# A change to a kernel

A Trainium2 kernel in raw Bass. Each change is traced through the code before it is run; then its result is given, and at the end why.

## The inputs

From the reference program:

~~~python
kernel_name = 'mk_vit_tower_postln_d1_tok_img256_r4_67c5bc'
~~~

The reference program's inputs, by name, type and shape:

~~~text
x: float32 [64, 64, 64, 64]
L0_tok_ln_q_w: float32 [64]
L0_tok_ln_q_b: float32 [64]
L0_tok_Wq: float32 [64, 64]
L0_tok_ln_kv_w: float32 [64]
L0_tok_ln_kv_b: float32 [64]
L0_tok_Wkv: float32 [128, 64]
L0_tok_proj_w: float32 [64, 64]
L0_tok_proj_b: float32 [64]
L0_attn_a: float32 [64]
L0_attn_W_B: float32 [64, 64]
L0_attn_b_B: float32 [64]
L0_attn_W_C: float32 [64, 64]
L0_attn_b_C: float32 [64]
L0_attn_W_D: float32 [64, 64]
L0_attn_b_D: float32 [64]
L0_ffn_sW1: float32 [64, 64]
L0_ffn_sb1: float32 [64]
L0_ffn_sW2: float32 [64, 128]
L0_ffn_sb2: float32 [128]
L0_ffn_sW3: float32 [128, 64]
L0_ffn_sb3: float32 [64]
L0_ffn_eW1: float32 [4, 64, 128]
L0_ffn_eb1: float32 [4, 128]
L0_ffn_eW2: float32 [4, 128, 64]
L0_ffn_eb2: float32 [4, 64]
L0_ffn_eW3: float32 [4, 64, 64]
L0_ffn_eb3: float32 [4, 64]
L0_ffn_gW: float32 [64, 4]
L0_ffn_gb: float32 [4]
~~~

## The kernel

This version passes the check below. Parts that the changes do not touch are left out, as marked.

~~~python
from contextlib import ExitStack
import numpy as np
import concourse.bass as bass
from concourse import mybir
ALU = mybir.AluOpType
ACT = mybir.ActivationFunctionType
AX = mybir.AxisListType
F32 = mybir.dt.float32
P = 128
B, C, H, W = 64, 64, 64, 64
S = 4
N_PIX = S * S
HEADS = 8
D = C // HEADS
HW = (H // S) * (W // S)
PAIRS = B // 2
UNITS = PAIRS
PX = H * W // 2
PT = HW // 2
CH = 512
NJ = PX // CH
E = 4
NF = 4
DT = 1.0 / HW
L = 16
NCK = HW // L
EPS = 1e-5
ITERS = PAIRS // 2
G = 2 * HW // P
K_ONES, K_CEN, K_EYE, K_IND, K_AVG, K_PATCH, K_UP, K_EPS, K_END = 0, 128, 256, 384, 448, 512, 576, 592, 593
V_LNQW, V_LNQB, V_LNKW, V_LNKB, V_PROJB, V_A, V_BB, V_BC, V_BD, N_VEC = range(10)
T_RAW, T_PROJ, T_VEC, T_END = 0, 384, 512, 512 + N_VEC
R_SSM, R_EW1, R_SW1, R_SW2, R_SW3, R_EW2, R_EW3, R_GW, R_B3, R_GB, R_EB, R_END = (
# ... lines 34 to 42 stand in the diff
    k[:, K_ONES:K_CEN] = blocks
    k[:, K_CEN:K_EYE] = np.eye(P) - blocks
    k[:, K_EYE:K_IND] = np.eye(P)
    for b in range(2):
        for p in range(P):
            k[p, K_IND + 32 * b + 16 * b + p // D] = 1.0
            at = K_AVG + 32 * b + 16 * b + HEADS * (p // C)
            k[p, at:at + HEADS] = 1.0 / C
    for p in range(P):
        for b in range(2):
            k[p, K_PATCH + 32 * b + 16 * b + (p % W) // S] = 1.0
    for e in range(E):
        for f in range(E):
            k[:, K_UP + E * e + f] = float(f >= e)
    k[:, K_EPS] = EPS
    return k
def build(nc, t):
    ctx = ExitStack()
    with ctx:
        def sb(name, *shape):
            return ctx.enter_context(nc.sbuf_tensor("sb_" + name, list(shape), F32))
        def sem(name):
            return ctx.enter_context(nc.semaphore(name))
        banks = [ctx.enter_context(nc.psum_tensor(f"bank{i}", [P, CH], F32)) for i in range(8)]
        arena = sb("arena", P, NF * 2 * PX)
        hT = sb("hT", P, PAIRS * HW)
# ... lines 69 to 71 left out
        prodv = sb("prodv", P, 8, CH)
# ... lines 73 to 79 left out
        vstat = sb("vstat", P, CH)
        rstd = sb("rstd", P, CH)
        score = sb("score", P, CH)
        wgt = sb("wgt", P, CH)
# ... lines 84 to 88 left out
        wT = sb("wT", P, 2, CH)
# ... lines 90 to 97 left out
        sv = sb("sv", P, N_SV)
        cz = sb("cz", P, L + 1, 2)
        cv = sb("cv", P, L + 1, 2)
# ... lines 101 to 105 left out
        wssm = rest_w[:, R_SSM:R_EW1].rearrange("p (a n) -> p a n", a=3)
# ... lines 107 to 128 left out
        x = arena[:, :].rearrange("p (m b n) -> p m b n", m=NF, b=2)
# ... lines 130 to 158 left out
        rstd_ready = sem("rstd_ready")
        bias_term_mm = sem("bias_term_mm")
        bias_term_ready = sem("bias_term_ready")
        keys_mm = sem("keys_mm")
        keys_times_q = sem("keys_times_q")
        scores_mm = sem("scores_mm")
        scores_scaled = sem("scores_scaled")
        scores_biased = sem("scores_biased")
        score_max_ready = sem("score_max_ready")
        score_max_spread = sem("score_max_spread")
        scores_shifted = sem("scores_shifted")
        scores_exp = sem("scores_exp")
        exp_summed = sem("exp_summed")
        sum_inverted = sem("sum_inverted")
        inverse_sum_ready = sem("inverse_sum_ready")
        weights_raw = sem("weights_raw")
        weights_ready = sem("weights_ready")
        weights_turned = sem("weights_turned")
        weights_copied = sem("weights_copied")
        values_mm = sem("values_mm")
        values_weighted = sem("values_weighted")
        aggregate_mm = sem("aggregate_mm")
        aggregate_copied = sem("aggregate_copied")
        aggregate_turned = sem("aggregate_turned")
        aggregate_ready = sem("aggregate_ready")
        projected_mm = sem("projected_mm")
# ... lines 185 to 193 stand in the diff
        residual_ready = sem("residual_ready")
        centred_mm = sem("centred_mm")
        centred_squared = sem("centred_squared")
        norm_variance_mm = sem("norm_variance_mm")
        norm_log_ready = sem("norm_log_ready")
        norm_rstd_ready = sem("norm_rstd_ready")
        normed_ready = sem("normed_ready")
        logits_mm = sem("logits_mm")
        logits_biased = sem("logits_biased")
        logits_max = sem("logits_max")
        logits_shifted = sem("logits_shifted")
        logits_exp = sem("logits_exp")
        logits_sum = sem("logits_sum")
        logits_inverse = sem("logits_inverse")
        gates_ready = sem("gates_ready")
        gates_compared = sem("gates_compared")
        ties_found = sem("ties_found")
        ties_counted = sem("ties_counted")
        wins_ready = sem("wins_ready")
        rank_ready = sem("rank_ready")
        gate_max = sem("gate_max")
        gates_shifted = sem("gates_shifted")
        gates_exp = sem("gates_exp")
        picked = sem("picked")
        picked_sum = sem("picked_sum")
# ... lines 219 to 239 left out
        def count(value):
            return max(value, 0) if isinstance(value, int) else value
        def pipeline(eng, step, total):
# ... lines 243 to 245 left out
            with eng.Fori(1, (total - tail) // NF) as k:
# ... lines 247 to 250 left out
        ring = banks[0:3]
        bank_s, bank_sq, bank_mu, bank_ag, bank_t = banks[3:8]
        RING_K, RING_P, RING_V = 1, 9, 10
        mix = arena[:, :]
        pos = [0]
        def cut(n):
            a = mix[:, pos[0]:pos[0] + n]
            pos[0] += n
            return a
        h2 = cut(2 * CH).rearrange("p (i n) -> p i n", i=2)
        sq3 = cut(CH)
        ln3 = cut(CH)
        h1s = cut(CH)
        h1e = cut(8 * CH).rearrange("p (m e n) -> p m e n", m=2, e=E)
        h2s = cut(2 * CH).rearrange("p (m n) -> p m n", m=2)
        h2e = cut(4 * CH).rearrange("p (m q n) -> p m q n", m=2, q=2)
        eprod = cut(2 * CH).rearrange("p (r n) -> p r n", r=2)
        esum2 = cut(CH).rearrange("p (r m e c) -> p r m e c", r=2, m=2, e=2)
        gsum = cut(CH)
        ysb = cut(CH)
        ycen = cut(CH)
        ysq = cut(CH)
        out_t = cut(2 * CH).rearrange("p (i a n) -> p i a n", i=2, a=2)
        lg = cut(32)
        lgx = cut(32)
        gat = cut(32)
        pick = cut(32)
        wmoe = cut(32)
        l8 = cut(8 * 8).rearrange("p (a n) -> p a n", a=8)
        y8 = cut(8 * 4).rearrange("p (a n) -> p a n", a=4)
# ... lines 281 to 298 stand in the diff
        bank_o = banks[6:8]
        def mixture(eng, step):
            for i in range(2):
                step(i, i)
            with eng.Fori(1, ITERS // 2 - 1) as k:
                for p in range(2):
                    step(2 * k + p, p)
            for i in range(ITERS - 2, ITERS):
                step(i, i % 2)
        def fixed(j):
            return min(2 * j + 3, 2 * L)
        block = ctx.enter_context(nc.Block())
        @block.sync
        def _(sp):
            def load(u, m):
                sp.wait_ge(values_mm, count((u - NF) * 8 + 8))
                half = m % 2
                for b in range(2):
                    src = t["x"][(u - half) + b]
                    sp.dma_start(x[:, m, b, :], src[:, half * PX:(half + 1) * PX]).then_inc(x_in[m], 16)
            sp.dma_start(tok_w[:, :], t["tok_w"]).then_inc(tok_in, 16)
            load(0, 0)
            sp.dma_start(const[:, :], t["const"]).then_inc(const_in, 16)
            for u in range(1, NF):
                load(u, u)
            sp.dma_start(rest_w[:, :], t["rest_w"]).then_inc(rest_in, 16)
            with sp.Fori(1, UNITS // NF) as k:
# ... lines 326 to 334 left out
            with sp.Fori(0, ITERS // 2) as k:
# ... lines 336 to 340 left out
        def _(pool):
            def patch_sums(u, m):
# ... lines 343 to 346 left out
                for i in range(2):
                    pool.tensor_tensor(out[i], rows[:, :, 2 * i], rows[:, :, 2 * i + 1], ALU.add).then_inc(row_pairs_added, 1)
                pool.wait_ge(row_pairs_added, 2 * u + 2)
                pool.tensor_tensor(rows2[:, 0, :], rows2[:, 0, :], rows2[:, 1, :], ALU.add).then_inc(rows_added, 1)
# ... lines 351 to 353 left out
                pool.tensor_tensor(two, four[:, :, 0:2], four[:, :, 2:4], ALU.add).then_inc(half_rows_added, 1)
                pool.wait_ge(half_rows_added, u + 1)
                pool.wait_ge(mean_taken, 2 * u)
                pool.tensor_tensor(sum16[:, :], two[:, :, 0], two[:, :, 1], ALU.add).then_inc(patch_summed, 1)
            def softmax(u):
# ... lines 359 to 364 left out
                pool.tensor_tensor(sc, sc, spread(cbias), ALU.add).then_inc(scores_biased, 1)
                pool.wait_ge(score_max_spread, u + 1)
                pool.tensor_tensor(sc, sc, spread(smxs), ALU.subtract).then_inc(scores_shifted, 1)
                pool.wait_ge(scores_exp, u + 1)
                pool.wait_ge(weights_turned, u)
                pool.tensor_tensor(wgt[:, :], score[:, :], rstd[:, :], ALU.mult).then_inc(weights_raw, 1)
                pool.wait_ge(weights_raw, u + 1)
                pool.wait_ge(inverse_sum_ready, u + 1)
                pool.tensor_tensor(wg, wg, spread(srz), ALU.mult).then_inc(weights_ready, 1)
# ... lines 374 to 376 left out
            def step(n, m):
                if not isinstance(n, int) or n + 2 < UNITS:
                    patch_sums(n + 2, (m + 2) % NF)
                if not isinstance(n, int) or n + 1 < UNITS:
                    softmax(n + 1)
            pipeline(pool, step, UNITS)
            def combine(i):
                for g in range(G):
                    pool.wait_ge(experts_weighted, G * i + g + 1)
                    pool.wait_ge(gated_summed, count(G * i + g - 1))
                    pr = eprod[:, g % 2, :].rearrange("p (m e c) -> p m e c", m=2, e=E)
                    half = esum2[:, g % 2]
                    pool.tensor_tensor(half, pr[:, :, 0:2], pr[:, :, 2:4], ALU.add).then_inc(half_summed, 1)
# ... lines 390 to 392 left out
                    pool.tensor_tensor(gsum[:, g * P:(g + 1) * P].rearrange("p (m c) -> p m c", m=2),
                                       half[:, :, 0], half[:, :, 1], ALU.add).then_inc(gated_summed, 1)
            def rows(a):
                return a.rearrange("p (n c) -> p n c", c=C)
            def finish(i, p):
                pool.wait_ge(mean_ready, i + 1)
                pool.tensor_tensor(rows(ycen), rows(ysb), y8[:, 1, :][:, :, None].to_broadcast([P, 8, C]),
                                   ALU.subtract).then_inc(out_centred, 1)
                pool.wait_ge(out_rstd_ready, i + 1)
                pool.wait_ge(stored[p], count((i - p) * (STORE // 2)))
                pool.tensor_tensor(out_t[:, p].rearrange("p a (n c) -> p (a n) c", c=C), rows(ycen),
                                   y8[:, 3, :][:, :, None].to_broadcast([P, 8, C]),
                                   ALU.mult).then_inc(out_ready, 1)
            def mstep(i, p):
                if not isinstance(i, int) or i >= 1:
# ... lines 408 to 412 left out
        def _(act):
            act.preload_act_table_set("natural_log_exp_and_others")
            act.wait_ge(setup_mm, 1)
            act.activation(wqkv[:, :, :].rearrange("p a n -> p (a n)"), banks[0][:, 0:3 * P], ACT.Copy).then_inc(weights_centred, 1)
# ... lines 417 to 420 left out
            def q_rstd(u):
# ... lines 422 to 425 left out
                act.activation(qstat[:, :], qstat[:, :], ACT.Ln, bias=eps).then_inc(q_log_ready, 1)
# ... lines 427 to 429 left out
            def query(u, m):
                act.wait_ge(q_scaled, u + 1)
                act.wait_ge(bias_term_mm, count(u - 1))
                act.wait_ge(keys_times_q, count(8 * u - 8))
                act.activation(qbuf[:, m % 2].rearrange("p b n t -> p (b n) t"),
                               qraw[:, :, None].to_broadcast([P, 2 * PT, S]), ACT.Identity,
                               scale=float(C) ** -0.5, bias=bqkv[:, 0:1]).then_inc(q_ready, 1)
# ... lines 437 to 450 left out
            def pixel_rstd(u):
                act.wait_ge(variance_ready, u + 1)
                act.activation(vstat[:, :], vstat[:, :], ACT.Ln, bias=eps).then_inc(log_ready, 1)
# ... lines 454 to 459 left out
            def copy_w(u, m):
                act.wait_ge(weights_turned, u + 1)
                act.wait_ge(values_weighted, count(8 * u - 8))
# ... lines 463 to 486 left out
            expo(0)
            pixel_mean(1)
            def step(n, m):
                nxt = not isinstance(n, int) or n + 1 < UNITS
                nxt2 = not isinstance(n, int) or n + 2 < UNITS
                prev = not isinstance(n, int) or n >= 1
                if nxt:
                    score_bias(n + 1)
                if prev:
                    copy_agg(n - 1)
                    copy_turned(n - 1)
                if nxt:
                    pixel_rstd(n + 1)
                if nxt2:
                    squares(n + 2, (m + 2) % NF, 0)
                copy_w(n, m)
                if nxt2:
                    squares(n + 2, (m + 2) % NF, 1)
                    take_means(n + 2, (m + 2) % NF)
                    q_rstd(n + 2)
                    query(n + 2, m)
                if nxt:
                    expo(n + 1)
                if nxt2:
                    pixel_mean(n + 2)
            pipeline(act, step, UNITS)
# ... lines 513 to 532 stand in the diff
                act.wait_ge(norm_variance_mm, i)
                act.activation(sq3, bank_cen[:, :], ACT.Square).then_inc(centred_squared, 1)
            def norm_rstd(i):
                act.wait_ge(norm_variance_mm, i + 1)
                act.wait_ge(normed_ready, i)
                act.activation(ln3, bank_var[:, :], ACT.Ln, bias=eps).then_inc(norm_log_ready, 1)
                act.wait_ge(norm_log_ready, i + 1)
                act.activation(ln3, ln3, ACT.Exp, scale=-0.5).then_inc(norm_rstd_ready, 1)
            def relu(i, k):
                act.wait_ge(hidden_mm, 15 * i + k + 1)
                if k == 0:
                    dst, bias = h1s, ebias[:, 6:7]
                elif k < 9:
                    dst, bias = h1e[:, (k - 1) // E, (k - 1) % E], ebias[:, (k - 1) % E:(k - 1) % E + 1]
                elif k < 11:
                    dst, bias = h2s[:, k - 9], ebias[:, 7:8]
                else:
                    dst, bias = h2e[:, (k - 11) // 2, (k - 11) % 2], ebias[:, 4 + (k - 11) % 2:5 + (k - 11) % 2]
                act.activation(dst, ring[k % 3][:, :], ACT.Relu, bias=bias).then_inc(hidden_ready, 1)
            def out_sq(i):
                act.wait_ge(out_centred, i + 1)
                act.wait_ge(out_square_sum, i)
                act.activation(ysq, ycen, ACT.Square).then_inc(out_squared, 1)
            def out_rstd(i):
                act.wait_ge(out_square_sum, i + 1)
                act.activation(y8[:, 2, :], y8[:, 2, :], ACT.Ln, scale=1.0 / C, bias=eps).then_inc(out_log_ready, 1)
# ... lines 559 to 563 left out
            def mstep(i, p):
                nxt = not isinstance(i, int) or i + 1 < ITERS
                prev = not isinstance(i, int) or i >= 1
# ... lines 567 to 595 left out
        def _(pe):
            pe.wait_ge(const_in, 16)
            pe.wait_ge(weights_scaled, 3)
            pe.matmul(banks[0][:, 0:3 * P], centre, scaled[:, :],
                      start=True, stop=True).then_inc(setup_mm, 1)
            pe.matmul(banks[1][:, 0:1], raw[:, 0 * P:1 * P], vec(V_LNQB), start=True, stop=True)
            pe.matmul(banks[1][:, 1:2], raw[:, 1 * P:2 * P], vec(V_LNKB), start=True, stop=True)
            pe.matmul(banks[1][:, 2:3], raw[:, 2 * P:3 * P], vec(V_LNKB), start=True, stop=True).then_inc(setup_mm, 1)
            pe.wait_ge(weights_scaled, 4)
            pe.matmul(banks[2][:, 0:1], projw[:, :], bqkv[:, 2:3], start=True, stop=True).then_inc(setup_mm, 1)
# ... lines 606 to 614 left out
            def head_sums(bank, what, b, src):
                for j in range(NJ):
                    mm = pe.matmul(bank[32 * j:32 * j + 32, :], what, src[:, j * CH:(j + 1) * CH],
# ... lines 618 to 631 left out
            def ring_free(u, idx):
                first = isinstance(u, int) and u <= 1
                last = isinstance(u, int) and u == UNITS - 1
                if idx <= 2:
                    if first:
                        pe.wait_ge(keys_times_q, 8 * u)
                    else:
                        pe.wait_ge(values_weighted, count(8 * (u - 2) + 6 + idx))
                elif idx == 3:
                    pe.wait_ge(bias_term_ready, u + 1)
                elif idx < RING_P:
                    pe.wait_ge(keys_times_q, count(8 * u + idx - 3))
                elif idx == RING_P:
                    if isinstance(u, int) and u >= UNITS - 2:
# ... lines 646 to 648 left out
                elif idx < RING_V + 2:
                    if last:
                        pe.wait_ge(values_weighted, 8 * u)
                    else:
                        pe.wait_ge(keys_times_q, count(8 * (u + 1) + idx - 3))
                elif idx == RING_V + 2:
                    pe.wait_ge(tokens_ready, u)
                else:
                    pe.wait_ge(values_weighted, count(8 * u + idx - RING_V - 2))
# ... lines 658 to 665 left out
            def keys(u, m, c):
                ring_free(u, RING_K + c)
                b, j = c // NJ, c % NJ
                pe.matmul(ring[(RING_K + c) % 3][:, :], wqkv[:, 1, :], x[:, m, b, j * CH:(j + 1) * CH],
# ... lines 670 to 681 left out
            def values(u, m, c):
                ring_free(u, RING_V + c)
                b, j = c // NJ, c % NJ
                for r in range(4):
                    at = j * CH + r * P
                    mm = pe.matmul(ring[(RING_V + c) % 3][:, r * P:(r + 1) * P], x[:, m, b, at:at + P],
# ... lines 688 to 724 left out
            def step(n, m):
                prev = not isinstance(n, int) or n >= 1
                nxt = not isinstance(n, int) or n + 1 < UNITS
                nxt2 = not isinstance(n, int) or n + 2 < UNITS
# ... lines 729 to 736 left out
                    for c in range(2, 5):
                        keys(n + 1, m1, c)
                turn_weights(n)
                if nxt:
                    for c in range(5, 8):
                        keys(n + 1, m1, c)
                if prev:
                    project(n - 1)
                if nxt:
                    scores(n + 1, 0)
                for c in range(8):
                    values(n, m, c)
                    if c == 0 and nxt2:
                        query(n + 2, m2)
                    if c == 1 and nxt:
                        scores(n + 1, 1)
                    if c == 4 and nxt2:
                        pixel_means(n + 2, m2)
                    if c == 5:
                        aggregate(n, 0)
                if nxt2:
                    pixel_squares(n + 2, m2)
                aggregate(n, 1)
            pipeline(pe, step, UNITS)
            turn_aggregate(UNITS - 1)
# ... lines 762 to 785 stand in the diff
                pe.wait_ge(logits_biased, i)
                pe.matmul(bank_var[:, :], ones64, sq3, start=True, stop=True).then_inc(norm_variance_mm, 1)
            def logits(i, p):
                pe.wait_ge(normed_ready, i + 1)
                pe.wait_ge(norm_log_ready, i + 1)
                pe.wait_ge(routing_copied, i)
                for g in range(G):
                    mm = pe.matmul(bank_var[:, 8 * g:8 * g + 8], h2[:, p, tokens_of(g)], gw[:, :],
                                   start=True, stop=True)
                mm.then_inc(logits_mm, 1)
            def ring_use(i, k):
                pe.wait_ge(hidden_ready, count(15 * i + k - 2))
                return ring[k % 3]
            def mstep(i, p):
                nxt = not isinstance(i, int) or i + 1 < ITERS
                if nxt:
                    centre_rows(i + 1)
                pe.matmul(ring_use(i, 0)[:, :], sw1[:, :], h2[:, p, :], start=True, stop=True).then_inc(hidden_mm, 1)
                for k in range(1, 9):
                    pe.matmul(ring_use(i, k)[:, :], ew1[:, (k - 1) // E, (k - 1) % E, :], h2[:, p, :],
                              start=True, stop=True).then_inc(hidden_mm, 1)
                if nxt:
                    variance(i + 1)
                for k in range(9, 11):
                    pe.wait_ge(hidden_ready, 15 * i + 1)
# ... lines 811 to 821 left out
                if nxt:
                    pe.wait_ge(norm_log_ready, i + 2)
                else:
                    pe.wait_ge(logits_biased, i + 1)
                pe.transpose(bank_var[0:32, 0:P], wmoe, eye).then_inc(routing_turned, 1)
                for g in range(G):
                    cols, toks = slice(g * P, (g + 1) * P), tokens_of(g)
                    pe.wait_ge(experts_weighted, count(G * i + g - 1))
                    pe.wait_ge(hidden_ready, 15 * i + 15)
                    for im in range(2):
                        for q in range(2):
                            at = im * 256 + q * P
                            mm = pe.matmul(bank_o[g % 2][:, at:at + P], h2e[:, im, q, toks], ew3[:, q, :],
                                           start=True, stop=True)
                    mm.then_inc(experts_mm, 1)
                    if g == 0:
                        pe.wait_ge(sum_ready, i)
                        pe.wait_ge(routing_copied, i + 1)
                    pe.matmul(bank_base[:, cols], h2[:, p, toks], eye, start=True, stop=False, skip_group_check=True)
                    for im in range(2):
                        pe.matmul(bank_base[:, g * P + C * im:g * P + C * im + C], h2s[:, im, toks], sw3[:, :],
                                  start=False, stop=False, skip_group_check=True)
                    mm = pe.matmul(bank_base[:, cols], wmT[0:33, p, :], b3[0:33, g, :],
                                   start=False, stop=True, skip_group_check=True)
                mm.then_inc(base_done, 1)
                if nxt:
                    logits(i + 1, (p + 1) % 2)
            pe.wait_ge(residual_ready, N_RES)
            pe.wait_ge(ones_row, 1)
            centre_rows(0)
            variance(0)
            logits(0, 0)
            mixture(pe, mstep)
        @block.vector
        def _(dve):
            n_coefs = [0]
            def link(ins):
                n_coefs[0] += 1
                ins.then_inc(coefs, 1)
                dve.wait_ge(coefs, n_coefs[0])
            dve.memset(wmT[32:33, :, :], 1.0).then_inc(ones_row, 1)
            dve.wait_ge(tok_in, 16)
            for n, v in ((0, V_LNQW), (1, V_LNKW), (2, V_LNKW)):
                dve.tensor_scalar(scaled[:, n * P:(n + 1) * P], raw[:, n * P:(n + 1) * P], vec(v), None,
                                  ALU.mult).then_inc(weights_scaled, 1)
            def svc(n):
                return sv[:, n:n + 1]
            link(dve.tensor_scalar(svc(SV_A), vec(V_A), DT * DT, None, ALU.mult))
            link(dve.tensor_scalar(svc(SV_S), svc(SV_A), 1.0, None, ALU.add))
            link(dve.reciprocal(svc(SV_S), svc(SV_S)))
            link(dve.scalar_tensor_tensor(svc(SV_NM), svc(SV_A), -1.0, svc(SV_S), ALU.mult, ALU.mult))
            link(dve.tensor_scalar(svc(SV_F), svc(SV_S), DT * DT, None, ALU.mult))
            link(dve.tensor_tensor(svc(SV_FB), svc(SV_F), vec(V_BB), ALU.mult))
            link(dve.tensor_tensor(svc(SV_CD), vec(V_BC), vec(V_BD), ALU.add))
            link(dve.tensor_scalar(svc(SV_NS), svc(SV_S), -1.0, None, ALU.mult))
            link(dve.tensor_scalar(svc(SV_G), svc(SV_S), 1.0, None, ALU.add))
            link(dve.tensor_tensor(svc(SV_G), svc(SV_G), svc(SV_NM), ALU.add))
            for a, n in ((cz, 0), (cz, 1), (cv, 0), (cv, 1)):
                link(dve.memset(a[:, 0, n:n + 1], float((a is cz) == (n == 0))))
            for j in range(L):
                link(dve.tensor_scalar(cacc[:, :], cz[:, j, :], svc(SV_NM), None, ALU.mult))
                link(dve.scalar_tensor_tensor(cv[:, j + 1, :], cv[:, j, :], svc(SV_S), cacc[:, :], ALU.mult, ALU.add))
                link(dve.tensor_tensor(cz[:, j + 1, :], cz[:, j, :], cv[:, j + 1, :], ALU.add))
            assert n_coefs[0] == N_COEFS
            dve.wait_ge(setup_mm, 2)
            dve.tensor_copy(bqkv[:, 1:3], banks[1][:, 1:3]).then_inc(biases_ready, 1)
            dve.tensor_scalar(bqkv[:, 0:1], banks[1][:, 0:1], float(C) ** -0.5, None, ALU.mult).then_inc(biases_ready, 1)
            dve.wait_ge(biases_ready, 2)
            dve.wait_ge(const_in, 16)
            dve.tensor_scalar(indbk[:, :], const[:, K_IND:K_AVG], bqkv[:, 1:2], None, ALU.mult).then_inc(weights_scaled, 1)
            dve.wait_ge(setup_mm, 3)
            dve.tensor_tensor(bqkv[:, 3:4], banks[2][:, 0:1], vec(V_PROJB), ALU.add).then_inc(weights_scaled, 1)
            def query_var(u):
                dve.wait_ge(q_mean_squared, u + 1)
                dve.tensor_tensor(qstat[:, :], bank_sq[:, 2 * PT:4 * PT], qstat[:, :], ALU.subtract).then_inc(q_variance_ready, 1)
            def query_scaled(u):
# ... lines 898 to 900 left out
                dve.tensor_tensor(qraw[:, :], bank_mu[:, 0:2 * PT], qrstd[:, :], ALU.mult).then_inc(q_scaled, 1)
            def pixel_var(u):
                dve.wait_ge(mean_squared, u + 1)
                dve.wait_ge(pixel_square_mm, u + 1)
                dve.tensor_tensor(vstat[:, :], bank_sq[:, :], vstat[:, :], ALU.subtract).then_inc(variance_ready, 1)
            def key_products(u, m, c):
# ... lines 907 to 910 left out
                if j == 0:
                    dve.wait_ge(scores_mm, count(2 * u - 1 + b))
                shape = "p (h s n) -> p h s n"
                q = qbuf[:, m % 2, b, 32 * j:32 * j + 32, :].rearrange("p (h w) t -> p h (w t)", h=2)
                dve.tensor_tensor(prodk[:, b, j * CH:(j + 1) * CH].rearrange(shape, h=2, s=S),
                                  ring[(RING_K + c) % 3][:, :].rearrange(shape, h=2, s=S),
                                  q[:, :, None, :].to_broadcast([P, 2, S, W]),
                                  ALU.mult).then_inc(keys_times_q, 1)
            def score_scale(u):
# ... lines 920 to 922 left out
                dve.tensor_tensor(score[:, :], bank_s[:, :], rstd[:, :], ALU.mult).then_inc(scores_scaled, 1)
# ... lines 924 to 932 left out
            def score_sum(u):
                dve.wait_ge(scores_exp, u + 1)
                dve.tensor_reduce(ssm[:, :].rearrange("p (h w) -> p h w", h=2), by_patch(score), AX.XY,
                                  ALU.add).then_inc(exp_summed, 1)
# ... lines 937 to 943 left out
            def value_products(u, m, c):
# ... lines 945 to 948 left out
                if j == 0:
                    dve.wait_ge(aggregate_mm, count(2 * u - 1 + b))
                k = wT[:, m % 2, :].rearrange("p (r k) -> p r k", r=4)[:, :, 32 * j + 16 * b:32 * j + 16 * b + 16]
                shape = "p (r k d) -> p r k d"
                dve.tensor_tensor(prodv[:, c, :].rearrange(shape, r=4, d=D),
                                  ring[(RING_V + c) % 3][:, :].rearrange(shape, r=4, d=D),
                                  k[:, :, :, None].to_broadcast([P, 4, 16, D]), ALU.mult).then_inc(values_weighted, 1)
            def tokens(u, m):
                dve.wait_ge(projected_mm, u + 1)
                half = m % 2
                pairs = hT[:, :].rearrange("p (g b n) -> p g b n", b=2, n=HW)
                dst = pairs[:, (u - half) // 2, :, half * PT:(half + 1) * PT]
                dve.scalar_tensor_tensor(dst, ring[RING_P % 3][:, 0:2 * PT].rearrange("p (b n) -> p b n", b=2),
                                         bqkv[:, 3:4], means[:, m, 0, :].rearrange("p (b n) -> p b n", b=2),
                                         ALU.add, ALU.add).then_inc(tokens_ready, 1)
# ... lines 964 to 972 left out
            score_sum(0)
            score_inverse(0)
            def step(n, m):
                nxt = not isinstance(n, int) or n + 1 < UNITS
                nxt2 = not isinstance(n, int) or n + 2 < UNITS
                m1 = (m + 1) % NF
                if nxt:
                    pixel_var(n + 1)
                if nxt:
                    for c in range(8):
                        key_products(n + 1, m1, c)
                if not isinstance(n, int) or n >= 1:
                    tokens(n - 1, (m - 1) % NF)
                for c in range(8):
                    value_products(n, m, c)
                    if c == 0 and nxt2:
                        query_var(n + 2)
                    if c == 1 and nxt:
                        score_scale(n + 1)
                    if c == 2 and nxt2:
                        query_scaled(n + 2)
                    if c == 4 and nxt:
                        score_max(n + 1)
                if nxt:
                    score_sum(n + 1)
# ... lines 998 to 1048 stand in the diff
                dve.tensor_tensor(h2[:, p, :], bank_cen[:, :], ln3, ALU.mult).then_inc(normed_ready, 1)
            def by_row(a):
                return a.rearrange("p (n e) -> p n e", e=E)
            def spread(a):
                return a[:, :, None].to_broadcast([P, 8, E])
            def routing(i):
                mx, sm, rc, m1, tot, inv = (l8[:, n, :] for n in range(6))
                dve.wait_ge(logits_mm, i + 1)
                dve.tensor_tensor(by_row(lg), by_row(bank_var[:, 0:32]), gbias[:, None, :].to_broadcast([P, 8, E]),
                                  ALU.add).then_inc(logits_biased, 1)
                dve.wait_ge(logits_biased, i + 1)
                dve.tensor_reduce(mx, by_row(lg), AX.X, ALU.max).then_inc(logits_max, 1)
                dve.wait_ge(logits_max, i + 1)
                dve.tensor_tensor(by_row(lgx), by_row(lg), spread(mx), ALU.subtract).then_inc(logits_shifted, 1)
                dve.wait_ge(logits_exp, i + 1)
                dve.tensor_reduce(sm, by_row(lgx), AX.X, ALU.add).then_inc(logits_sum, 1)
                dve.wait_ge(logits_sum, i + 1)
                dve.reciprocal(rc, sm).then_inc(logits_inverse, 1)
                dve.wait_ge(logits_inverse, i + 1)
                dve.tensor_tensor(by_row(gat), by_row(lgx), spread(rc), ALU.mult).then_inc(gates_ready, 1)
                dve.wait_ge(gates_ready, i + 1)
                dve.tensor_reduce(m1, by_row(gat), AX.X, ALU.max).then_inc(gate_max, 1)
                dve.wait_ge(gate_max, i + 1)
                dve.tensor_tensor(by_row(pick), by_row(gat), spread(m1), ALU.subtract).then_inc(gates_shifted, 1)
                own = by_row(gat)[:, :, :, None].to_broadcast([P, 8, E, E])
                other = by_row(gat)[:, :, None, :].to_broadcast([P, 8, E, E])
# ... lines 1075 to 1080 left out
                dve.tensor_tensor(ti, ti, up, ALU.mult).then_inc(ties_counted, 1)
                dve.wait_ge(ties_counted, i + 1)
                dve.tensor_tensor(beat, beat, tie, ALU.subtract).then_inc(wins_ready, 1)
                dve.wait_ge(wins_ready, i + 1)
                dve.tensor_reduce(by_row(lg), bt, AX.X, ALU.add).then_inc(rank_ready, 1)
                dve.wait_ge(rank_ready, i + 1)
                dve.wait_ge(gates_exp, i + 1)
                dve.scalar_tensor_tensor(pick, lg, 1.5, pick, ALU.is_lt, ALU.mult).then_inc(picked, 1)
                dve.wait_ge(picked, i + 1)
                dve.tensor_reduce(tot, by_row(pick), AX.X, ALU.add).then_inc(picked_sum, 1)
# ... lines 1091 to 1093 left out
                dve.tensor_tensor(by_row(wmoe), by_row(pick), spread(inv), ALU.mult).then_inc(routing_ready, 1)
            def weigh(i, g):
                dve.wait_ge(experts_mm, G * i + g + 1)
                dve.wait_ge(half_summed, count(G * i + g - 1))
                w8 = wmoe[:, 8 * g:8 * g + 8][:, :, None].to_broadcast([P, 8, C])
                dve.tensor_tensor(eprod[:, g % 2, :].rearrange("p (n c) -> p n c", c=C),
                                  bank_o[g % 2][:, :].rearrange("p (n c) -> p n c", c=C), w8,
                                  ALU.mult).then_inc(experts_weighted, 1)
            def rows(a):
                return a.rearrange("p (n c) -> p n c", c=C)
            def total(i):
# ... lines 1105 to 1107 left out
                dve.tensor_tensor(ysb, bank_base[:, :], gsum, ALU.add).then_inc(sum_ready, 1)
                dve.wait_ge(sum_ready, i + 1)
                dve.tensor_reduce(y8[:, 0, :], rows(ysb), AX.X, ALU.add).then_inc(sum_added, 1)
                dve.wait_ge(sum_added, i + 1)
                dve.tensor_scalar(y8[:, 1, :], y8[:, 0, :], 1.0 / C, None, ALU.mult).then_inc(mean_ready, 1)
            def square_sum(i):
                dve.wait_ge(out_squared, i + 1)
                dve.wait_ge(out_rstd_ready, i)
                dve.tensor_reduce(y8[:, 2, :], rows(ysq), AX.X, ALU.add).then_inc(out_square_sum, 1)
            normed(0, 0)
            def mstep(i, p):
                prev = not isinstance(i, int) or i >= 1
# ... lines 1120 to 1124 left out
                if not isinstance(i, int) or i + 1 < ITERS:
# ... lines 1126 to 1131 left out
_OUT = (B, HW, C)
# ... lines 1133 to 1135 left out
def _tokenizer_pack(a):
    out = np.zeros((P, T_END), np.float32)
    wkv = a["L0_tok_Wkv"]
    for n, w in enumerate((a["L0_tok_Wq"], wkv[0:C], wkv[C:2 * C], a["L0_tok_proj_w"])):
        _blocks(out, T_RAW + n * P, w.T)
    for n, name in enumerate(("tok_ln_q_w", "tok_ln_q_b", "tok_ln_kv_w", "tok_ln_kv_b", "tok_proj_b",
# ... lines 1142 to 1145 left out
def _rest_pack(a):
    out = np.zeros((P, R_END), np.float32)
    for n, name in enumerate("BCD"):
# ... lines 1149 to 1151 left out
    for i in range(2):
        r = slice(C * i, C * i + C)
# ... lines 1154 to 1156 left out
        for e in range(E):
            at = R_EW1 + (E * i + e) * P
            out[r, at:at + P] = a["L0_ffn_eW1"][e]
        for q in range(2):
            at = R_EW3 + q * P + C * i
            out[r, at:at + C] = a["L0_ffn_eW3"][2 * q + i]
            out[r, R_EB + 4 + q] = a["L0_ffn_eb2"][2 * q + i]
        for g in range(G):
            at = R_B3 + g * P + C * i
            out[8 * g + E * i:8 * g + E * i + E, at:at + C] = a["L0_ffn_eb3"]
            out[32, at:at + C] = a["L0_ffn_sb3"]
# ... lines 1168 to 1173 left out
def kernel(**inputs):
# ... lines 1175 to 1177 left out
    arrays = {
        "x": np.ascontiguousarray(a["x"]).reshape(PAIRS, P, H * W),
# ... lines 1180 to 1185 left out
    t["out"] = nc.dram_tensor("out", (PAIRS, 2, HW, C), F32, kind="ExternalOutput").ap()
# ... lines 1187 to 1189 left out
~~~

## The check

Each version is built for the chip and then run in the instruction-level simulator with its race detector on. The run must end, and the outputs must be finite and agree with the reference within bounds. A version can fail by a data race, a semaphore race, a deadlock, NaN or inf, wrong values, a read of memory that it has not written, or a refusal by the build. The simulator fills memory that was never written with NaN and refuses most reads of bytes that still belong to an earlier tile.

## Change 1, to the kernel above

~~~diff
--- before.py
+++ after.py
@@ -34,9 +34,11 @@
     0, 384, 1408, 1536, 1792, 1856, 2112, 2368, 2376, 2888, 2892, 2900)
 SV_A, SV_S, SV_NM, SV_F, SV_FB, SV_CD, SV_NS, SV_G, N_SV = range(9)
 N_COEFS = 14 + 3 * L
-N_MIX = 8
+HP = PAIRS * HW // 2
+HS = HP // L
+N_PIECE = HP // CH
 STORE = 4 * 16
-N_RES = L // 2
+N_RES = 4
 def shape_constants():
     k = np.zeros((P, K_END), np.float32)
     blocks = np.kron(np.eye(2), np.ones((C, C))) / C
@@ -185,9 +187,9 @@
         tokens_ready = sem("tokens_ready")
         drive_mm = sem("drive_mm")
         force_ready = sem("force_ready")
-        scan_step = sem("scan_step")
-        carry_step = sem("carry_step")
-        chunk_fixed = sem("chunk_fixed")
+        scan_step = [sem(f"scan_step{h}") for h in range(2)]
+        carry_step = [sem(f"carry_step{h}") for h in range(2)]
+        chunk_fixed = [sem(f"chunk_fixed{h}") for h in range(2)]
         mixed_mm = sem("mixed_mm")
         gelu_ready = sem("gelu_ready")
         silu_ready = sem("silu_ready")
@@ -281,18 +283,20 @@
         beat = cut(P)
         tie = cut(P)
         assert pos[0] <= NF * 2 * PX
-        force = arena[:, 0:PAIRS * HW]
-        z = arena[:, PAIRS * HW:2 * PAIRS * HW]
+        force = arena[:, 0:2 * HP]
+        z = arena[:, 2 * HP:4 * HP]
         vel = xsq[:, 0, 0:CH]
         zin = xsq[:, 0, 2 * CH:3 * CH]
         vin = xsq[:, 0, 3 * CH:4 * CH]
         ctmp = xsq[:, 1, 0:2 * PAIRS]
         def chunk(a, n):
             return a.rearrange("p (n k) -> p n k", k=CH)[:, n, :]
-        def at(j):
-            return slice(j * CH, (j + 1) * CH)
-        def tokens_at(j):
-            return hT[:, :].rearrange("p (n j) -> p j n", j=L)[:, j]
+        def at(h, j):
+            return slice(h * HP + j * HS, h * HP + (j + 1) * HS)
+        def piece(h, n, size=CH):
+            return slice(h * HP + n * size, h * HP + (n + 1) * size)
+        def tokens_at(h, n, steps):
+            return hT[:, h * HP:(h + 1) * HP].rearrange("p (n j) -> p j n", j=L)[:, n * steps:(n + 1) * steps]
         def tokens_of(g):
             return slice((g // 2) * HW + g % 2, (g // 2 + 1) * HW, 2)
         bank_cen, bank_var, bank_base = banks[3], banks[4], banks[5]
@@ -513,20 +517,21 @@
             copy_agg(UNITS - 1)
             copy_turned(UNITS - 1)
             act.wait_ge(coefs, N_COEFS)
-            for j in range(L):
-                act.wait_ge(drive_mm, j + 1)
-                act.activation(force[:, at(j)], banks[j % 2][:, :], ACT.Identity,
+            for n in range(2 * N_PIECE):
+                act.wait_ge(drive_mm, n + 1)
+                act.activation(force[:, piece(0, n)], banks[n % 2][:, :], ACT.Identity,
                                scale=sv[:, SV_F:SV_F + 1], bias=sv[:, SV_FB:SV_FB + 1]).then_inc(force_ready, 1)
-            act.preload_act_table(ACT.Gelu)
-            for j in range(L):
-                act.wait_ge(mixed_mm, j + 1)
-                act.activation(force[:, at(j)], banks[j % N_MIX][:, :], ACT.Gelu,
-                               bias=sv[:, SV_CD:SV_CD + 1]).then_inc(gelu_ready, 1)
-            act.preload_act_table(ACT.Silu)
-            for n in range(N_RES):
-                act.wait_ge(gelu_ready, L)
-                a = force[:, n * 2 * CH:(n + 1) * 2 * CH]
-                act.activation(a, a, ACT.Silu).then_inc(silu_ready, 1)
+            for h in range(2):
+                act.preload_act_table(ACT.Gelu)
+                for n in range(N_PIECE):
+                    act.wait_ge(mixed_mm, N_PIECE * h + n + 1)
+                    act.activation(force[:, piece(h, n)], banks[n][:, :], ACT.Gelu,
+                                   bias=sv[:, SV_CD:SV_CD + 1]).then_inc(gelu_ready, 1)
+                act.preload_act_table(ACT.Silu)
+                act.wait_ge(gelu_ready, N_PIECE * (h + 1))
+                for n in range(N_RES):
+                    a = force[:, piece(h, n, HP // N_RES)]
+                    act.activation(a, a, ACT.Silu).then_inc(silu_ready, 1)
             act.preload_act_table_set("natural_log_exp_and_others")
             def norm_sq(i):
                 act.wait_ge(centred_mm, i + 1)
@@ -762,24 +767,31 @@
             project(UNITS - 1)
             pe.wait_ge(tokens_ready, UNITS)
             pe.wait_ge(rest_in, 16)
-            for j in range(L):
-                pe.wait_ge(force_ready, count(j - 1))
-                pe.matmul(banks[j % 2][:, :], wssm[:, 0, :], tokens_at(j), start=True, stop=True).then_inc(drive_mm, 1)
-            def direct(j):
-                if j < N_MIX:
-                    pe.wait_ge(force_ready, L)
+            for n in range(2 * N_PIECE):
+                pe.wait_ge(force_ready, count(n - 1))
+                pe.matmul(banks[n % 2][:, :], wssm[:, 0, :], tokens_at(n // N_PIECE, n % N_PIECE, 2),
+                          start=True, stop=True).then_inc(drive_mm, 1)
+            def direct(h, n):
+                if h == 0:
+                    pe.wait_ge(force_ready, 2 * N_PIECE)
                 else:
-                    pe.wait_ge(gelu_ready, j - N_MIX + 1)
-                pe.matmul(banks[j % N_MIX][:, :], wssm[:, 2, :], tokens_at(j), start=True, stop=False)
-            for j in range(N_MIX):
-                direct(j)
-            for j in range(L):
-                pe.wait_ge(chunk_fixed, fixed(j))
-                pe.matmul(banks[j % N_MIX][:, :], wssm[:, 1, :], z[:, at(j)], start=False, stop=True).then_inc(mixed_mm, 1)
-                if 1 <= j <= L - N_MIX:
-                    direct(j - 1 + N_MIX)
+                    pe.wait_ge(gelu_ready, n + 1)
+                pe.matmul(banks[n][:, :], wssm[:, 2, :], tokens_at(h, n, 2), start=True, stop=False)
+            for n in range(N_PIECE):
+                direct(0, n)
+            for h in range(2):
+                for n in range(N_PIECE):
+                    pe.wait_ge(chunk_fixed[h], fixed(2 * n + 1))
+                    pe.matmul(banks[n][:, :], wssm[:, 1, :], z[:, piece(h, n)],
+                              start=False, stop=True).then_inc(mixed_mm, 1)
+                    if h == 0 and n > 0:
+                        direct(1, n - 1)
+                if h == 0:
+                    direct(1, N_PIECE - 1)
             def centre_rows(i):
                 pe.wait_ge(normed_ready, i)
+                if isinstance(i, int) and i == 1:
+                    pe.wait_ge(residual_ready, 2 * N_RES)
                 pe.matmul(bank_cen[:, :], centre, chunk(hT[:, :], i), start=True, stop=True).then_inc(centred_mm, 1)
             def variance(i):
                 pe.wait_ge(centred_squared, i + 1)
@@ -998,51 +1010,84 @@
                     score_inverse(n + 1)
             pipeline(dve, step, UNITS)
             tokens(UNITS - 1, (UNITS - 1) % NF)
-            dve.wait_ge(force_ready, 1)
-            dve.tensor_copy(z[:, at(0)], force[:, at(0)]).then_inc(scan_step, 1)
-            for j in range(1, L):
-                dve.wait_ge(scan_step, 2 * j - 1)
+            def scan_first(h):
+                dve.wait_ge(force_ready, N_PIECE * h + 1)
+                dve.tensor_copy(z[:, at(h, 0)], force[:, at(h, 0)]).then_inc(scan_step[h], 1)
+            def scan_ahead(h, j):
+                dve.wait_ge(scan_step[h], 2 * j - 1)
                 if j + 1 < L:
-                    dve.wait_ge(force_ready, j + 2)
-                    dve.scalar_tensor_tensor(force[:, at(j + 1)], z[:, at(j - 1)], sv[:, SV_NS:SV_NS + 1],
-                                             force[:, at(j + 1)], ALU.mult, ALU.add).then_inc(scan_step, 1)
-                dve.scalar_tensor_tensor(z[:, at(j)], z[:, at(j - 1)], sv[:, SV_G:SV_G + 1], force[:, at(j)],
-                                         ALU.mult, ALU.add).then_inc(scan_step, 1)
-            dve.wait_ge(scan_step, 2 * L - 2)
-            dve.tensor_tensor(vel, z[:, at(L - 1)], z[:, at(L - 2)], ALU.subtract).then_inc(scan_step, 1)
+                    dve.wait_ge(force_ready, N_PIECE * h + (j + 1) // 2 + 1)
+                    dve.scalar_tensor_tensor(force[:, at(h, j + 1)], z[:, at(h, j - 1)], sv[:, SV_NS:SV_NS + 1],
+                                             force[:, at(h, j + 1)], ALU.mult, ALU.add).then_inc(scan_step[h], 1)
+            def scan_on(h, j):
+                dve.wait_ge(scan_step[h], 2 * j - 1)
+                dve.scalar_tensor_tensor(z[:, at(h, j)], z[:, at(h, j - 1)], sv[:, SV_G:SV_G + 1], force[:, at(h, j)],
+                                         ALU.mult, ALU.add).then_inc(scan_step[h], 1)
+            def seqs(a, h):
+                return a[:, h * HS:(h + 1) * HS]
             def start(a, c):
                 return a.rearrange("p (n c) -> p n c", c=NCK)[:, :, c]
-            ends = z[:, at(L - 1)]
-            dve.memset(start(zin, 0), 0.0).then_inc(carry_step, 1)
-            dve.memset(start(vin, 0), 0.0).then_inc(carry_step, 1)
-            dve.wait_ge(scan_step, 2 * L - 1)
-            with dve.Fori(0, (NCK - 1) // 3) as k:
-                for r in range(3):
-                    c = 3 * k + r
-                    done = 12 * k + 4 * r + 2
-                    for o, (coef, loc) in enumerate(((cz, start(ends, c)), (cv, start(vel, c)))):
-                        dve.wait_ge(carry_step, done)
-                        dve.scalar_tensor_tensor(ctmp[:, o * PAIRS:(o + 1) * PAIRS], start(zin, c), coef[:, L, 0:1], loc,
-                                                 ALU.mult, ALU.add).then_inc(carry_step, 1)
-                    for o, (coef, dst) in enumerate(((cz, zin), (cv, vin))):
-                        dve.wait_ge(carry_step, done + 1 + o)
-                        dve.scalar_tensor_tensor(start(dst, c + 1), start(vin, c), coef[:, L, 1:2],
-                                                 ctmp[:, o * PAIRS:(o + 1) * PAIRS],
-                                                 ALU.mult, ALU.add).then_inc(carry_step, 1)
-            dve.wait_ge(carry_step, 2 + 4 * (NCK - 1))
-            for j in range(L + 1):
-                if j < L:
-                    dve.scalar_tensor_tensor(z[:, at(j)], zin, cz[:, j + 1, 0:1], z[:, at(j)],
-                                             ALU.mult, ALU.add).then_inc(chunk_fixed, 1)
+            def scan_last(h):
+                dve.wait_ge(scan_step[h], 2 * L - 2)
+                dve.tensor_tensor(seqs(vel, h), z[:, at(h, L - 1)], z[:, at(h, L - 2)],
+                                  ALU.subtract).then_inc(scan_step[h], 1)
+                dve.memset(start(seqs(zin, h), 0), 0.0).then_inc(carry_step[h], 1)
+                dve.memset(start(seqs(vin, h), 0), 0.0).then_inc(carry_step[h], 1)
+            def tmp(h, o):
+                return ctmp[:, (2 * h + o) * (PAIRS // 2):(2 * h + o + 1) * (PAIRS // 2)]
+            def carry_from(h, c):
+                dve.wait_ge(scan_step[h], 2 * L - 1)
+                dve.wait_ge(carry_step[h], 4 * c + 2)
+                for o, (coef, loc) in enumerate(((cz, z[:, at(h, L - 1)]), (cv, seqs(vel, h)))):
+                    dve.scalar_tensor_tensor(tmp(h, o), start(seqs(zin, h), c), coef[:, L, 0:1], start(loc, c),
+                                             ALU.mult, ALU.add).then_inc(carry_step[h], 1)
+            def carry_to(h, c):
+                for o, (coef, dst) in enumerate(((cz, zin), (cv, vin))):
+                    dve.wait_ge(carry_step[h], 4 * c + 4)
+                    dve.scalar_tensor_tensor(start(seqs(dst, h), c + 1), start(seqs(vin, h), c), coef[:, L, 1:2], tmp(h, o),
+                                             ALU.mult, ALU.add).then_inc(carry_step[h], 1)
+            def fix_z(h, j):
+                dve.wait_ge(carry_step[h], 4 * NCK - 2)
+                dve.scalar_tensor_tensor(z[:, at(h, j)], seqs(zin, h), cz[:, j + 1, 0:1], z[:, at(h, j)],
+                                         ALU.mult, ALU.add).then_inc(chunk_fixed[h], 1)
+            def fix_v(h, j):
+                dve.wait_ge(chunk_fixed[h], max(2 * j, 1))
+                dve.scalar_tensor_tensor(z[:, at(h, j)], seqs(vin, h), cz[:, j + 1, 1:2], z[:, at(h, j)],
+                                         ALU.mult, ALU.add).then_inc(chunk_fixed[h], 1)
+            def residual(h):
+                for n in range(N_RES):
+                    dve.wait_ge(silu_ready, N_RES * h + n + 1)
+                    dst = tokens_at(h, n, L // N_RES)
+                    out = force[:, piece(h, n, HP // N_RES)].rearrange("p (j n) -> p j n", n=HS)
+                    dve.scalar_tensor_tensor(dst, dst, 2.0, out, ALU.mult, ALU.add).then_inc(residual_ready, 1)
+            scan_first(0)
+            for j in range(1, L):
+                scan_ahead(0, j)
+                scan_on(0, j)
+            scan_last(0)
+            scan_first(1)
+            for j in range(1, L):
+                carry_from(0, j - 1)
+                scan_ahead(1, j)
+                carry_to(0, j - 1)
+                scan_on(1, j)
+            scan_last(1)
+            for j in range(L):
+                if j < NCK - 1:
+                    carry_from(1, j)
+                fix_z(0, j)
+                if j < NCK - 1:
+                    carry_to(1, j)
                 if j > 0:
-                    dve.wait_ge(chunk_fixed, max(2 * j - 2, 1))
-                    dve.scalar_tensor_tensor(z[:, at(j - 1)], vin, cz[:, j, 1:2], z[:, at(j - 1)],
-                                             ALU.mult, ALU.add).then_inc(chunk_fixed, 1)
-            for n in range(N_RES):
-                dve.wait_ge(silu_ready, n + 1)
-                dst = hT[:, :].rearrange("p (n j) -> p j n", j=L)[:, 2 * n:2 * n + 2]
-                dve.scalar_tensor_tensor(dst, dst, 2.0, force[:, n * 2 * CH:(n + 1) * 2 * CH].rearrange("p (j n) -> p j n", j=2),
-                                         ALU.mult, ALU.add).then_inc(residual_ready, 1)
+                    fix_v(0, j - 1)
+            fix_v(0, L - 1)
+            for j in range(L):
+                fix_z(1, j)
+                if j > 0:
+                    fix_v(1, j - 1)
+            fix_v(1, L - 1)
+            residual(0)
+            residual(1)
             def normed(i, p):
                 dve.wait_ge(norm_rstd_ready, i + 1)
                 dve.wait_ge(base_done, count(i - 1))
~~~

### Trace

1. The hunks, in order.
   - Constants: N_MIX goes; HP = 32·256/2 = 4096, HS = 256, N_PIECE = 8, N_RES = 4.
   - Semaphores: scan_step, carry_step and chunk_fixed become one per half.
   - Views: force is arena 0:8192 and z is 8192:16384, with at(h,j) of 256 columns, piece(h,n) of 512, and tokens_at(h,n,steps).
   - ACT: 16 force pieces, then per half 8 Gelu pieces from banks[n] and 4 Silu pieces.
   - PE: drive matmuls on banks 0 and 1, direct and mixed on banks 0 to 7 twice, and centre_rows gains a wait at i == 1.
   - DVE: scan, carry, fix and residual are split by half, and scan, carry and fix are interleaved; the Fori goes.

2. Layout. Half h of hT is columns 4096h to 4096h+4095, which is 16 pairs × 256 tokens. "(n j)" with j = 16 gives n = pair·16 + chunk, 256 values. tokens_at(h, n, 2) is [P, 2, 256], or 512 values for one 2 KiB bank. Its order is step-major, and piece(h, n) holds at(h, 2n) and at(h, 2n+1), so they match. piece(0, n) for n = 8..15 runs to 8192 and equals piece(1, n-8). The moving operand has 512 elements, within one matmul. It has two free dimensions against a flat output; the Trainium skill does not forbid this, and later element dims run along the partition, which is what is meant here.

3. Drive. PE n waits force_ready ≥ n-1 and writes bank n%2. At n = 2 it needs 1, so bank 0 has been evacuated. At n = 15 it needs 14, so piece 13 is out of bank 1. ACT waits drive_mm ≥ n+1. This closes.

4. Scan of half h. scan_first waits force_ready ≥ 8h+1 (steps 0 and 1) and brings scan_step[h] to 1. At j = 1, scan_ahead waits 1 and force_ready ≥ 8h+2 for step 2, giving 2; scan_on waits 1 and gives 3. At j = 7, both wait 13: z(6) was counted 13 and force(7) was updated at count 12. Step 8 needs force_ready ≥ 8h+5, which is piece 4. At j = 15, scan_on waits 29 and gives 30. scan_last waits 30 and gives 31. Every read is covered.

5. Carries. Two memsets give 2. carry_from(h,0) waits scan_step ≥ 31 and carry ≥ 2, giving 3 and 4. carry_to waits 4 for both writes, giving 5 and 6. carry_from(h,1) waits 6, so the temporaries are free. At c = 14, carry_from waits 58 and the end is 62 = 4·16-2, which fix_z asks for. Half 0 runs c = 0..14 in the second scan loop and half 1 in the first fixing loop. tmp(h,o) spans (2h+o)·16, up to 64, inside ctmp. start(seqs(zin,h),c) has 256/16 = 16 values, which agrees. The halves do not overlap in vel, zin, vin or ctmp.

6. Fixing. fix_z(0) gives 1, then fix_z(j) is count 2j and fix_v(j-1) is 2j+1; the last fix_v(15) is 32. fix_v(h,j) waits max(2j,1): 1 at j = 0, 14 at j = 7, 30 at j = 15, each the count of its fix_z. PE piece n waits fixed(2n+1): 5 at n = 0 (fix_v(1) is 5), 17 at n = 3, 32 at n = 7. All z reads are covered. Could a Gelu overwrite force that a scan still reads? mixed_mm for half h follows chunk_fixed[h], which follows carry_step[h] and scan_step[h] ≥ 31, so no.

7. Banks within the mixing. direct(0, n) waits force_ready ≥ 16. direct(1, n-1) follows mixed(0, n) and waits gelu_ready ≥ n, so Gelu(0, n-1) has read bank n-1. direct(1, 7) waits 8. ACT waits mixed_mm ≥ 8h+n+1. start=True clears bits only in its own bank. There is no wait cycle either: ACT's Silu of half 0 needs gelu_ready 8, which needs only half 0 of the fixing.

8. Residuals. silu_ready 4h+n+1 covers piece(h, n, 1024), steps 4n to 4n+3; dst and out are both [P, 4, 256]. Half 0 of hT is no longer read by PE: silu(0) follows Gelu(0,*), which follows mixed(0,*), and the skill's TensorE page has matmuls complete in program order. Half 1's direct reads touch other columns. residual_ready ends at 8.

9. Readers of hT in the mixture. centre_rows(i) reads columns 512i to 512i+511. i = 0 needs residual(0), given by "pe.wait_ge(residual_ready, N_RES)" = 4. i = 1 waits 8, and mstep(0) passes the integer 1, so the wait is issued. Columns of half 1 begin at i = 8. The data is covered.

10. What else did the old wait of residual_ready = 8 cover? Before, every residual followed a Silu that waited for gelu_ready ≥ L, so every bank had been read by ACT. Now 4 residuals imply silu_ready ≥ 4, which is half 0 only. In ACT's order Gelu(1,0..7) comes after those Silus. centre_rows(0) writes "bank_cen" with start=True, and "bank_cen, bank_var, bank_base = banks[3], banks[4], banks[5]". Gelu(1,3) reads banks[3][:, :] and raises gelu_ready to 12.

11. Is there another chain from Gelu(1,3) to centre_rows(0)? PE's waits before it, from the drive on, are force_ready ≤ 16, chunk_fixed[0] and chunk_fixed[1] ≤ 32 (DVE only), gelu_ready ≤ 8, residual_ready ≥ 4, ones_row ≥ 1 and normed_ready ≥ 0. DVE's waits before residual(0) ends are force_ready, its own semaphores and silu_ready ≤ 4. None is raised by ACT after Silu(0,3). mixed(1,3) precedes both, but orders only the write that Gelu reads, not the next write. The pair stays unordered on the same bank and partitions. By the skill's PSUM page a TensorE write and a ScalarE read there collide. In time, the half-1 Gelu may well be finished by then, since DVE has four 1024-element residuals to do, yet no semaphore says so.

12. Neighbours. variance(0) writes bank 4 after centred_squared ≥ 1, an ACT instruction behind all Gelus and Silus, so bank 4 closes. sq3 (arena 1024:1536) overlays force half 0, and its ACT write waits centred_mm, itself behind residual_ready 4. h1e crosses into force half 1, but its writes follow mstep(0) on PE after the wait for 8. Bank 3 is the only opening.

13. Weighing: the arithmetic, counts and data waits hold, and no deadlock appears. The one fault is PE's centre_rows(0) write to bank 3 against ACT's Gelu(1,3) read, missing an order on every schedule; the values would probably still be right. A race detector that follows semaphores should report it.

Verdict before the run: it fails with a data race (chance of passing: 10 in 100).

### Result

The version failed with a data race.

~~~text
PsumBankConflict: PSUM bank conflict (core 0): PE WRITE(bank3) and the earlier Activation READ(bank3) both use PSUM bank 3, partitions 0-31, and nothing orders them: the earlier instruction is Activation instruction #545 and engine PE is only synchronized with Activation instructions through #541.
Prior Instruction I-1353 : ACT Activation wait:S[mixed_mm]>=12 out=[dt.float32@sb_arena_set+5632:[[16384, 128], [1, 512]]] in=[dt.float32@bank3_set:[[512, 128], [1, 512]], dt.float32@sb_sv_set+5:[[8, 128], [1, 1]], 1, 0] func=ActivationFunctionType.Gelu  update:S[gelu_ready]++1
Current Instruction I-3624 :  PE Matmult wait:S[normed_ready]>=0 out=[dt.float32@bank3_set:[[512, 128], [1, 512]]] in=[dt.float32@sb_hT_set:[[8192, 128], [1, 512]], dt.float32@sb_const_set+128:[[593, 128], [1, 128]]] start_tensor_calc=True stop_tensor_calc=True tile_size=(128, 128) tile_position=(0, 0)  update:S[centred_mm]++1
~~~

## Trying a fix

Steps 10 and 11 found this fault. Current I-3624 is centre_rows(0), the matmul that writes bank3; prior I-1353, Activation #545 with mixed_mm>=12, is Gelu(1,3), which raises gelu_ready to 12. PE's knowledge stops at Activation #541. PE needs a gelu_ready wait there.

~~~diff
--- before.py
+++ after.py
@@ -860,4 +860,5 @@
                     logits(i + 1, (p + 1) % 2)
             pe.wait_ge(residual_ready, N_RES)
+            pe.wait_ge(gelu_ready, 2 * N_PIECE)
             pe.wait_ge(ones_row, 1)
             centre_rows(0)
~~~

Count 16 includes Gelu(1,3)'s count 12 and every other bank read of the half-1 Gelus, so bank 3 closes. ACT raises 16 without needing anything PE does after its last mixed matmul, so no cycle forms. norm_sq(0) already sits behind those Gelus in ACT's order. hT keeps its split waits of 4 and 8. What remains is a fault hidden later, in the mixture's overlays or in left-out lines; none is visible. Chance of passing: 89 in 100.

The patched version passed the check.

The run confirms that the message is gone and no later fault appears; the patched version was not run on a chip. The patch cures the fault. It waits for 16 where Gelu(1,3) needs 12, so `centre_rows(0)` gives up overlap with the last four Gelus. `norm_sq(0)` follows all of them in ACT's order anyway. The split residual waits stay, and the printed code shows no other place to mend.

## Why change 1 failed

The Trainium skill's PSUM page gives the rule: a TensorE write and a ScalarE read of one bank and quadrant must not overlap. If they do, the chip raises `PSUM_COLLISION` and the read can be wrong. Before the change, every Silu waited `gelu_ready` ≥ L and PE waited for all 8 residuals, which covered all 16 reads. Whether the two overlap here on a chip is not run.

The trace in hindsight. The verdict before the run was right, and steps 10 and 11 decided it: the old wait for 8 residuals also covered the Gelu reads, and no other chain reaches Gelu(1,3).

Recounted, `carry_step` ends at 62 and `chunk_fixed` at 32 for each half, and PE's `gelu_ready` waits stopped at 8 in the failing version. Step 12's claim that bank 3 is the only opening rests on the printed waits: `variance(0)` follows ACT's `norm_sq(0)`, and `mstep(0)` writes the other banks after the wait for 8 residuals. The pass does not test that claim, because a wait for 16 covers the half-1 Gelu reads of every bank. The pass supports steps 3 to 9 on counts, values and absence of deadlock in the simulator. Step 11's remark that the Gelu may well be finished by then stays open for a chip.

To carry over. When a batch of work is split in halves and the next phase starts after the first half's count, list every PSUM bank the next phase uses and check that the waits before each use still imply that the other half's last access to the same bank and quadrant by another engine is over, not only that the input data is ready.
